# A change to a kernel

A Trainium2 kernel in raw Bass. Each change is traced through the code before it is run; then its result is given, and at the end why.

## The inputs

From the reference program:

~~~python
kernel_name = 'mk_xattn_ffn_d1_seqx_r2_4f4bd9'
~~~

The reference program's inputs, by name, type and shape:

~~~text
x: float32 [8, 512, 2048]
ctx_4096: float32 [8, 512, 2048]
L0_ffn_A_w: float32 [512, 2048]
L0_ffn_B_w: float32 [2048, 512]
L0_ffn_Wq_w: float32 [16, 2048]
L0_ffn_keys: float32 [64, 16]
~~~

## The kernel

This version passes the check below. Parts that the changes do not touch are left out, as marked.

~~~python
from contextlib import ExitStack
import numpy as np
import concourse.bass as bass
from concourse import mybir
F32 = mybir.dt.float32
F32R = mybir.dt.float32r
ALU = mybir.AluOpType
ACT = mybir.ActivationFunctionType
B, L, D = 8, 512, 2048
P = 128
CH = 512
GPB = D // CH
GROUPS = B * GPB
LT = L // P
CT = CH // P
# ... lines 16 to 18 left out
NFFN, EXPERTS, RANK, RDIM, TOPE = 512, 64, 8, 16, 16
# ... lines 20 to 22 left out
KD = D // P
KN = NFFN // P
# ... lines 25 to 107 left out
def build_program(nc, x, ctx, a_w, b_w, wq_w, keys, tables, out):
    with ExitStack() as st:
# ... lines 110 to 115 left out
        def ps(name, shape):
            return place[0].enter_context(nc.psum_tensor(name, shape, F32))
        def sem(name):
            return st.enter_context(nc.semaphore(name))
        ident, pace = sb("ident", [P, P]), sb("pace", [P, 32])
# ... lines 121 to 133 left out
        e, pick = sb("e", [P, CT, L]), sb("pick", [P, CT, L])
        v_neg[1], v_cyc[1] = sb("v_neg1", [P, 6, CH]), sb("v_cyc1", [P, 6, CH])
        w_hi, w_lo = sb("w_hi", [P, LT, CH], F32R), sb("w_lo", [P, LT, CH], F32R)
# ... lines 137 to 142 left out
        top, exp_top = sb("top", [P, CT, 16]), sb("exp_top", [P, CT, TOPK])
        neg_max, exp_sum, inv_sum = sb("neg_max", [P, CT]), sb("exp_sum", [P, CT]), sb("inv_sum", [P, CT])
        evac_ps = [ps(f"evac{s}", [P, CH]) for s in range(2)]
        lag_ps = [ps(f"lag{s}", [P, L]) for s in range(2)]
        pair_ps = ps("pair", [P, 4, CH])
# ... lines 148 to 154 left out
        xn, xt, xt_full = sb("xn", [P, D]), sb("xt", [P, 2, KD, P], F32R), sb("xt_full", [P, 2, 4, P])
        wq, keys4, q_sb = sb("wq", [P, KD, 32]), sb("keys4", [P, EXPERTS]), sb("q_sb", [P, P])
        best, best_neg, best_exp = sb("best", [P, TOPE]), sb("best_neg", [P, 1]), sb("best_exp", [P, TOPE])
        gate_sum, gate_inv = sb("gate_sum", [P, 1]), sb("gate_inv", [P, 1])
        scores, rest = sb("scores", [P, EXPERTS]), sb("rest", [P, EXPERTS])
        score_exp, gate = sb("score_exp", [P, EXPERTS]), sb("gate", [P, EXPERTS])
        zg = sb("zg", [P, NFFN])
        zt_hi, zt_lo = sb("zt_hi", [P, KN, P], F32R), sb("zt_lo", [P, KN, P], F32R)
        b_in = under("b_in", [P, 4, KN, 512])
        b_lo, b_hi = sb("b_lo", [P, 4, KN, 512], F32R), sb("b_hi", [P, 4, KN, 512], F32R)
# ... lines 165 to 170 stand in the diff
        stat_loaded, stat_used = sem("stat_loaded"), sem("stat_used")
        stat_summed, near_done, var_step = sem("stat_summed"), sem("near_done"), sem("var_step")
        norm_step, root_done, norm_ready = sem("norm_step"), sem("root_done"), sem("norm_ready")
        consts_set, squares_summed = sem("consts_set"), sem("squares_summed")
        x_loaded = [sem(f"x_loaded{n}") for n in range(2)]
        v_loaded, last_loaded, normed = sem("v_loaded"), sem("last_loaded"), sem("normed")
        att_loaded = sem("att_loaded")
        x_half, x_ready, v_half, v_ready = sem("x_half"), sem("x_ready"), sem("v_half"), sem("v_ready")
        evac_ready, evac_act, evac_dve, minus_done = sem("evac_ready"), sem("evac_act"), sem("evac_dve"), sem("minus_done")
        dc_scaled, dc_ready, dc_put = sem("dc_scaled"), sem("dc_ready"), sem("dc_put")
        w_hi_done, w_lo_done = sem("w_hi_done"), sem("w_lo_done")
        pair_ready, prod_ready, add_done = sem("pair_ready"), sem("prod_ready"), sem("add_done")
        lag_ready, cos_copied, lag_folded, low_copied, corr_summed = (
            sem("lag_ready"), sem("cos_copied"), sem("lag_folded"), sem("low_copied"), sem("corr_summed"))
        topk_step, exp_done, inv_done, picked = sem("topk_step"), sem("exp_done"), sem("inv_done"), sem("picked")
        weighted, w_folded, first_folded = sem("weighted"), sem("w_folded"), sem("first_folded")
        even_copied, att_done, stored = sem("even_copied"), sem("att_done"), sem("stored")
        rows_loaded = [[sem(f"rows_loaded{n}_{h}") for h in range(2)] for n in range(RING)]
        small_loaded, xin_loaded, out_stored = sem("small_loaded"), sem("xin_loaded"), sem("out_stored")
        cin_loaded, c_added = sem("cin_loaded"), sem("c_added")
        part_loaded = [sem(f"part_loaded{n}") for n in range(PARTS)]
        part_hi, part_lo = sem("part_hi"), sem("part_lo")
        x2_added, stat2_step, root2_done, norm2_ready = (
            sem("x2_added"), sem("stat2_step"), sem("root2_done"), sem("norm2_ready"))
        xn_ready, tp_ready = sem("xn_ready"), sem("tp_ready")
        tp_hi, tp_lo, tp_full = sem("tp_hi"), sem("tp_lo"), sem("tp_full")
# ... lines 197 to 202 stand in the diff
        x_t = x.rearrange("b (j p) d -> b p j d", p=P)
        ctx_t = ctx.rearrange("b (j p) d -> b p j d", p=P)
# ... lines 205 to 212 left out
        def at_group(arr, k, r, off):
            q, later = quarter(r, off)
# ... lines 215 to 220 stand in the diff
            return isinstance(i, int) and i == n
        def evac_cyc(i, n):
# ... lines 223 to 225 left out
        def evac_wt(i, n):
            return 12 * i + 4 + n - (8 if is_step(i, GROUPS) else 0)
        def pair_x(i, n):
            return n if is_step(i, 0) else 8 * i - 6 + n
        def pair_w(i, n):
            return 8 * i - 4 + n - (2 if is_step(i, GROUPS) else 0)
        def pair_out(i, n):
            return 8 * i + n - (2 if is_step(i, GROUPS) else 0)
        def prod_x(i, n):
            return n if is_step(i, 0) else 6 * i - 4 + n
        def prod_w(i, n):
            return 6 * i - 2 + n - (2 if is_step(i, GROUPS) else 0)
# ... lines 238 to 246 left out
        def folded_of(g, t):
            return first_folded if g == GROUPS - 1 and t < 2 else w_folded
        NORM_OPS = 5
        NORM_STEPS = LT + 1
        def steps(body):
            for i in range(GROUPS + 1):
                k, r = (i - 3) // GPB, (i - 3) % GPB
                body(k, r, i < GROUPS, i >= 1, i + 1 < GROUPS, k + 2 < B)
# ... lines 255 to 261 left out
        def tile_count(k, j):
# ... lines 263 to 268 stand in the diff
            return not (isinstance(u, int) and u + 2 >= TT)
# ... lines 270 to 281 left out
        def _(sp):
# ... lines 283 to 303 left out
            sp.dma_start(ident[:], tables["ident"]).then_inc(tables_loaded, 16)
            sp.dma_start(r_f[:, 0:4, :].rearrange("p n c -> p (n c)"), tables["wts"]).then_inc(tables_loaded, 16)
            sp.dma_start(back[:].rearrange("p n m -> p (n m)"), tables["back"]).then_inc(tables_loaded, 16)
            def body(k, r, a, b, f, s):
# ... lines 308 to 333 left out
                if b:
                    sp.wait_ge(att_done, i)
# ... lines 336 to 341 left out
            def load_others(k, j, h):
                t = RING * k + j
                if not (is_step(t, 0) and h == 0):
                    sp.wait_ge(c_added, 2 * t + h)
                sp.dma_start(cin[:], at_tile(out_halves, RING * k + partner(j))[:, HALVES[h]]).then_inc(cin_loaded, 16)
                if not (is_step(t, 0) and h == 0):
                    sp.wait_ge(x2_added, 2 * t + h)
                sp.dma_start(xin[:], at_tile(x_halves, t)[:, HALVES[h]]).then_inc(xin_loaded, 16)
# ... lines 350 to 353 left out
            def last_group(i):
# ... lines 355 to 369 left out
                load_others(0, 0, 1)
# ... lines 371 to 373 left out
                load_others(0, 1, 0)
            def last_step(i):
# ... lines 376 to 378 left out
                load_others(0, 1, 1)
# ... lines 380 to 382 left out
                sp.wait_ge(pair_ready, pair_w(i, 3) + 1)
# ... lines 384 to 393 stand in the diff
            def tile_step(u, k, r, a, b, f):
                if later_tile(u) and not (isinstance(u, int) and u < 2):
                    sp.wait_ge(out_stored, 16 * (2 * u - 2))
                    load_rows(k, 3 + r, 1)
                if later_tile(u) and b:
                    load_others(k, 3 + r, 1)
                if later_tile(u + 1):
                    load_others(k, 4 + r, 0)
                if is_step(u, 1):
                    sp.wait_ge(stored, 16 * GROUPS)
# ... lines 404 to 412 left out
        def _(pe):
# ... lines 414 to 417 left out
            def turn_tile(t, q):
# ... lines 419 to 428 stand in the diff
                    if q == 0:
                        pe.wait_ge(small_loaded, 32)
                elif q == 0:
                    pe.wait_ge(sc_copied, t)
                    pe.wait_ge(q_copied, t)
                pe.wait_ge(tp_full, tp_at(t, q) + 1)
                for j in range(4):
                    last = nc.tensor.matmul(sc_ps[32 * j:32 * j + 32, 0:P], wq[:, 4 * q + j, :], xt_full[:, q % 2, j, :],
                                            start=q == 0, stop=q == 3)
                last.then_inc(q_ready, 1)
            pe.wait_ge(fwd_loaded, 32)
            def body(k, r, a, b, f, s):
                i = 4 * k + 3 + r
                v = att_sb if is_step(i, 1) else vf
                def ctx_cyclic():
                    pe.wait_ge(v_ready, i + 1)
                    for n, fold in enumerate((0, 3, 2, 1)):
                        if n < 2:
                            if not is_step(i, 0):
                                pe.wait_ge(picked, CT * (i - 1) + n + 1)
                        else:
                            pe.wait_ge(evac_act, 6 * i + n - 1)
                        nc.tensor.matmul(evac_ps[n % 2][:], fwd[:, n, :], v[:, fold, :], start=True, stop=True).then_inc(evac_ready, 1)
                def x_spectrum(n):
# ... lines 453 to 456 left out
                    elif not is_step(i, 0):
                        if n == 0:
                            pe.wait_ge(even_copied, i - 1)
                        else:
                            pe.wait_ge(att_done, i - 1)
                    for part, (t, fold) in enumerate(((4, 0), (1, 3)) if n == 0 else ((2, 2), (3, 1))):
                        last = nc.tensor.matmul(pair_ps[:, 2 * n + part, :], fwd[:, t, :], xfs[i % 2][:, fold, :], start=True, stop=True)
                    last.then_inc(pair_ready, 1)
                def ctx_negacyclic(blocks):
                    for n in blocks:
# ... lines 467 to 472 left out
                        nc.tensor.matmul(evac_ps[n % 2][:], fwd[:, t, :], v[:, first, :], start=True, stop=False)
                        nc.tensor.matmul(evac_ps[n % 2][:], fwd[:, t + 1, :], v[:, second, :], start=False, stop=True).then_inc(evac_ready, 1)
                def turn_last():
# ... lines 476 to 488 stand in the diff
                        pe.wait_ge(tables_loaded, 16 * 4)
                    if is_step(i, GROUPS):
# ... lines 491 to 493 left out
                    for l in range(LT):
                        if l == 0 and a:
                            pe.wait_ge(evac_act, 6 * i + 6)
                        elif l == 1 and a:
                            pe.wait_ge(prod_ready, prod_x(i, 1) + 1)
                        elif l == 1:
                            pe.wait_ge(att_done, i - 1)
                        elif l == 3 and a:
                            pe.wait_ge(evac_dve, 2 * i + 2)
                        for t in range(CT):
                            last = nc.tensor.transpose(turned(l)[:, t * P:(t + 1) * P], pick[:, t, l * P:(l + 1) * P], ident[:])
                        last.then_inc(evac_ready, 1)
                def lag_share(t, row):
                    cols = (slice(0, P), slice(3 * P + 1, L), slice(P, 2 * P), slice(2 * P, 3 * P + 1))[row]
                    return nc.tensor.matmul(lag_ps[t % 2][:, cols], p_f[:, row, t * P:(t + 1) * P], lags[:, cols],
                                            start=True, stop=True)
                def first_corr():
# ... lines 511 to 514 left out
                    for t in (0, 1):
                        if not is_step(i, 0):
                            pe.wait_ge(picked, CT * (i - 1) + 3 + t)
# ... lines 518 to 529 left out
                def weights_spectrum(n):
# ... lines 531 to 537 left out
                    else:
                        pe.wait_ge(att_done, i - 1)
# ... lines 540 to 542 left out
                    for part, first in sorted(enumerate((cos_in, sin_in)), key=lambda pf: pf[1]):
                        if n == 0:
                            pe.wait_ge(w_lo_done, LT * (i - 1) + first + 2)
                        for h in range(2):
                            t = 4 * blk + 2 * part + h
                            last = split_mm(pair_ps[:, 2 * (n % 2) + part, :], wts_hi[:, t, :], wts_lo[:, t, :],
                                            w_hi[:, first + h, :], w_lo[:, first + h, :], h == 0, h == 1)
                    last.then_inc(pair_ready, 1)
# ... lines 551 to 587 left out
                if b:
# ... lines 589 to 597 left out
                    if is_step(i, GROUPS):
                        turn_tile(0, 2)
# ... lines 600 to 604 left out
                    if is_step(i, GROUPS):
                        turn_tile(0, 3)
                        queries(0, 1)
                    pe.wait_ge(add_done, prod_w(i, 3) + 1)
                    out_row(2, 2)
# ... lines 610 to 615 stand in the diff
                if b:
                    if is_step(u, 1):
                        pe.wait_ge(att_done, GROUPS)
                    pe.wait_ge(zg_ready, u)
                    for m in range(KN):
                        last = nc.tensor.transpose(zt_ps[:, m, :], zg[:, m * P:(m + 1) * P], ident[:])
                    last.then_inc(zt_ready, 1)
                if a:
                    pe.wait_ge(tp_hi, tp_at(u, 3) + 1)
                    pe.wait_ge(tp_lo, tp_at(u, 3) + 1)
                    for kt in range(KD):
# ... lines 627 to 638 stand in the diff
                        pe.wait_ge(part_lo, PARTS)
                    if not (is_step(u, 1) and q < 2):
                        pe.wait_ge(out_taken, out_at(u - 1, q) - 1)
                    for m in range(KN):
# ... lines 643 to 664 stand in the diff
        @block.vector
        def _(dve):
# ... lines 667 to 696 left out
            def first_fold():
                xf = xfs[0]
                for n in range(2):
                    dve.wait_ge(normed, 2 * n + 2)
                    nc.vector.tensor_tensor(half_fold[:, n, :], xf[:, 2 * n, :], xf[:, 2 * n + 1, :], ALU.add)
                    nc.vector.tensor_tensor(half_fold[:, 2 + n, :], xf[:, 2 * n, :], xf[:, 2 * n + 1, :], ALU.subtract).then_inc(x_half if n else x0_half, 1)
# ... lines 703 to 705 left out
                nc.vector.tensor_tensor(xf[:, 2:4, :], half_fold[:, 0:4:2, :], half_fold[:, 1:4:2, :], ALU.subtract).then_inc(x_ready, 1)
# ... lines 707 to 710 left out
            for q, buf in enumerate((e[:], pick[:], p_f[:], r_f[:, 4:8, :])):
# ... lines 712 to 720 left out
            def part_low(n):
                dve.wait_ge(part_hi, n + 1)
                nc.vector.tensor_tensor(part_of(n, a_lo, b_lo), part_of(n, a_in, b_in), part_of(n, a_hi, b_hi).bitcast(F32),
                                        ALU.subtract).then_inc(part_lo, 1)
# ... lines 725 to 731 stand in the diff
                for q in (2 * h, 2 * h + 1):
                    nc.vector.bn_stats(bn_x2[:, q, :], rows[slot][:, q * 512:(q + 1) * 512]).then_inc(stat2_step, 1)
            def tile_mean(t):
                hold(stat2_step, 9 * t + 4)
                nc.vector.bn_aggr(mean2, bn_x2.rearrange("p g s -> p (g s)")).then_inc(stat2_step, 1)
                dve.wait_ge(stat2_step, 9 * t + 5)
                nc.vector.tensor_scalar(root2, mean2[:, 1:2], EPS, None, ALU.add).then_inc(stat2_step, 1)
            def tile_normalizer(t):
                col = bass.ds(t, 1)
                dve.wait_ge(root2_done, t + 1)
                nc.vector.reciprocal(near2, near2).then_inc(stat2_step, 1)
                dve.wait_ge(stat2_step, 9 * t + 7)
                nc.vector.tensor_tensor(root2, root2, near2, ALU.mult).then_inc(stat2_step, 1)
                dve.wait_ge(stat2_step, 9 * t + 8)
                nc.vector.scalar_tensor_tensor(root2, root2, -0.5, near2, ALU.mult, ALU.mult).then_inc(stat2_step, 1)
                dve.wait_ge(stat2_step, 9 * t + 9)
                nc.vector.scalar_tensor_tensor(rstd2[:, col], root2, 1.5, near2, ALU.add, ALU.mult).then_inc(norm2_ready, 1)
                dve.wait_ge(norm2_ready, 2 * t + 1)
                nc.vector.scalar_tensor_tensor(shift2[:, col], mean2[:, 0:1], -1.0, rstd2[:, col],
                                               ALU.mult, ALU.mult).then_inc(norm2_ready, 1)
            def body(k, r, a, b, f, s):
# ... lines 753 to 772 left out
                def add_constant():
# ... lines 774 to 776 left out
                    nc.vector.tensor_tensor(dc, dc, lag_ps[0][0:1, :], ALU.add).then_inc(dc_ready, 1)
                def sums_of(tiles):
                    for second in (0, 1):
                        for t in tiles:
# ... lines 781 to 783 left out
                            if not second:
                                dve.wait_ge(cos_copied, CT * i + t + 1)
# ... lines 786 to 790 left out
                    for second in (0, 1):
                        for t in tiles:
                            high = lag_ps[t % 2][:].rearrange("p (h s n) -> p h s n", s=2, n=P)[:, :, 0, :]
                            low, total = (e[:, t, h * 2 * P:(h + 1) * 2 * P].rearrange("p (h n) -> p h n", n=P) for h in (1, 0))
                            if not second:
                                dve.wait_ge(low_copied, CT * i + t + 1)
# ... lines 797 to 824 left out
                def choose(t):
# ... lines 826 to 828 left out
                    nc.vector.scalar_tensor_tensor(e[:, t, :], left_in(t), NEG, e[:, t, :],
                                                   ALU.is_equal, ALU.mult).then_inc(picked, 1)
# ... lines 831 to 843 left out
                if a:
# ... lines 845 to 860 left out
                    elif not is_step(i, 1):
                        add_constant()
                        evac_sin(1)
                last_step = is_step(i, GROUPS)
                if b:
                    for l in range(LT):
                        if is_step(i, 1) and l == 1:
                            evac_sin(1)
# ... lines 869 to 875 stand in the diff
                    statistics(stat_in, 2, 2)
                elif a:
                    sums_of((0, 1))
# ... lines 879 to 886 stand in the diff
                        dve.wait_ge(pair_ready, pair_w(i, n) + 1)
# ... lines 888 to 898 left out
                            statistics(att_sb, 3, 3, (0,))
# ... lines 900 to 905 stand in the diff
                    tile_low(0, 1)
                    part_low(2)
                    tile_low(0, 2)
                    half_statistics(1, 1, 0)
                    tile_low(0, 3)
                    part_low(3)
                    half_statistics(1, 1, 1)
                    tile_mean(1)
                    tile_normalizer(1)
# ... lines 915 to 920 left out
                if is_step(i, GROUPS - 1):
                    choose_last()
                if b:
# ... lines 924 to 926 left out
                    nc.vector.tensor_tensor(att_sb[:, 2:4, :], att_sb[:, 2:4, :], pair_ps[:, 2:4, :], ALU.subtract).then_inc(att_done, 1)
                if s and r == 2 and k + 2 > 1:
# ... lines 929 to 941 stand in the diff
                    nc.vector.max(best[:, 0:8], scores[:]).then_inc(route_step, 1)
# ... lines 943 to 945 left out
                    hold(route_step, 5 * u + 3)
# ... lines 947 to 959 stand in the diff
                    dve.wait_ge(route_step, 5 * u + 5)
# ... lines 961 to 967 stand in the diff
                        dve.wait_ge(zt_ready, u)
                    nc.vector.tensor_tensor(zg[:].rearrange("p (e r) -> p e r", r=RANK),
                                            z_ps[:].rearrange("p (e r) -> p e r", r=RANK),
                                            gate[:].unsqueeze(2).broadcast_to((P, EXPERTS, RANK)), ALU.mult).then_inc(zg_ready, 1)
                def add_out(q):
                    if b:
                        cols = slice(q * 512, (q + 1) * 512)
# ... lines 975 to 986 stand in the diff
                    half_statistics(u + 2, (r + 3) % RING, 0)
                add_out(1)
# ... lines 989 to 1004 stand in the diff
                    part_low(7)
            each_tile(dve, tile_step)
        @block.scalar
        def _(act):
            def norm(k, r, off, tiles, src=None):
                for j in tiles:
                    t = slice(j, j + 1)
                    part = xfs[(3 + r + off) % 2][:, j, :]
                    nc.scalar.activation(part, part if src is None else src[:, j, :], ACT.Identity, bias=shift[:, t], scale=rstd[:, t]).then_inc(normed, 1)
# ... lines 1014 to 1017 left out
            def row_sums(g):
# ... lines 1019 to 1021 left out
                for j in range(LT):
                    nc.scalar.activation(stat_in[:, j, :], stat_in[:, j, :], ACT.Copy, scale=1.0 / D,
                                         accum_out=sum_x[:, j, g % GPB:g % GPB + 1]).then_inc(stat_summed, 1)
                if g % GPB == 0:
                    act.wait_ge(stat_summed, LT * (g + 1 - GPB))
                    nc.scalar.activation(near_mean[:], sum_x[:, :, 0], ACT.Copy, scale=-float(GPB)).then_inc(near_done, 1)
# ... lines 1028 to 1033 left out
            def root(m):
# ... lines 1035 to 1037 left out
                nc.scalar.activation(mv[:, :, 0], mv[:, :, 0], ACT.Copy, scale=-1.0).then_inc(root_done, 1)
                act.wait_ge(root_done, 3 * m + 1)
                nc.scalar.activation(y[:, :, 1], y[:, :, 0], ACT.Sqrt, scale=-2.0).then_inc(root_done, 1)
            def part_high(n):
                act.wait_ge(part_loaded[n], 16)
                nc.scalar.activation(part_of(n, a_hi, b_hi), part_of(n, a_in, b_in), ACT.Copy).then_inc(part_hi, 1)
            def tile_high(t, q):
                n = tp_at(t, q)
# ... lines 1046 to 1052 stand in the diff
                act.wait_ge(stat2_step, 9 * t + 6)
                nc.scalar.activation(norm_x[1][:, 0, 1:2], norm_x[1][:, 0, 0:1], ACT.Sqrt).then_inc(root2_done, 1)
            def norm_tile(t, slot):
                act.wait_ge(norm2_ready, 2 * t + 2)
                col = bass.ds(t, 1)
                nc.scalar.activation(xn[:], rows[slot][:], ACT.Identity, bias=shift2[:, col],
# ... lines 1059 to 1064 left out
            def body(k, r, a, b, f, s):
                i = 4 * k + 3 + r
                cur, before = (r + 1) % 2, r % 2
                def evac_from(bank, n, dst):
                    act.wait_ge(evac_ready, n + 1)
                    nc.scalar.activation(dst, evac_ps[bank][:], ACT.Copy).then_inc(evac_act, 1)
                def minus(dst, src, n):
                    act.wait_ge(evac_act, n)
                    nc.scalar.activation(dst, src, ACT.Copy, scale=-1.0).then_inc(minus_done, 1)
                def copy_even():
# ... lines 1075 to 1077 left out
                    nc.scalar.activation(att_sb[:, 2:4, :], pair_ps[:, 0:2, :], ACT.Copy).then_inc(even_copied, 1)
                def weigh(g, t):
                    act.wait_ge(inv_done, CT * g + t + 1)
                    act.wait_ge(picked, CT * g + t + 1)
                    nc.scalar.activation(e[:, t, :], e[:, t, :], ACT.Copy, scale=inv_sum[:, t:t + 1]).then_inc(weighted, 1)
                def middle_copy(g, t):
                    both = slice(t, t + 2)
                    act.wait_ge(weighted, CT * g + t + 2)
                    nc.scalar.activation(pick[:, both, 0:L:2 * P], e[:, both, 2 * P::-2 * P], ACT.Copy).then_inc(folded_of(g, t), 1)
# ... lines 1087 to 1089 left out
                def cos_copies(tiles):
                    for t in tiles:
                        act.wait_ge(lag_ready, CT * i + t + 1)
                        nc.scalar.activation(e[:, t, 0:2 * P], lag_ps[t % 2][:, 0:2 * P], ACT.Copy).then_inc(cos_copied, 1)
                def low_copies(tiles):
                    for t in tiles:
                        act.wait_ge(lag_folded, corr_at(i, t, 1))
                        nc.scalar.activation(e[:, t, 2 * P:L].rearrange("p (h n) -> p h n", n=P),
                                             lag_ps[t % 2][:].rearrange("p (h s n) -> p h s n", s=2, n=P)[:, :, 1, :],
                                             ACT.Copy).then_inc(low_copied, 1)
# ... lines 1100 to 1118 left out
                if a:
                    for part in range(2):
                        evac_from(part, evac_cyc(i, 2 + part), v_cyc[cur][:, 3 + part, :])
# ... lines 1122 to 1127 left out
                if is_step(i, 0):
                    norm(k, r, 1, range(LT), pick)
# ... lines 1130 to 1133 left out
                if a:
# ... lines 1135 to 1137 left out
                    if not is_step(i, 0):
                        act.wait_ge(picked, CT * (i - 1) + 3)
                    nc.scalar.activation(lag_ps[0][0:1, :], v_last[0:1, :], ACT.Copy, scale=float(L)).then_inc(dc_scaled, 1)
                    minus(v_neg[cur][:, 2, :], v_neg[cur][:, 0, :], 6 * i + 5)
                    evac_from(0, evac_neg(i, 2), v_neg[cur][:, 3, :])
                    minus(v_neg[cur][:, 5, :], v_neg[cur][:, 3, :], 6 * i + 6)
# ... lines 1144 to 1150 stand in the diff
                    root(k + 2)
                if i + 2 < GROUPS and r != 3 and not is_step(i, 0):
                    norm_inputs(k, r, 2)
                    norm(k, r, 2, range(LT))
                if is_step(i, 0):
                    act.wait_ge(tables_loaded, 16 * 4)
                    nc.scalar.activation(wts_hi[:].rearrange("p n m -> p (n m)"),
                                         r_f[:, 0:4, :].rearrange("p n c -> p (n c)"), ACT.Copy).then_inc(tables_split, 1)
                if i > 1 and i + 2 < GPB * (B - 1):
                    row_sums(i + 2)
                    row_squares(i + 2)
                if i + 2 < GROUPS and r == 3:
# ... lines 1163 to 1171 stand in the diff
                    act.wait_ge(prod_ready, prod_w(i, 1) + 1)
                    norm_tile(0, 0)
                    act.wait_ge(first_folded, W_FOLDS // 2)
                    act.wait_ge(w_folded, W_FOLDS * GROUPS - W_FOLDS // 2)
                    part_high(3)
                if b:
                    act.wait_ge(add_done, prod_w(i, 2) + 1)
                    act.wait_ge(dc_ready, i)
                    nc.scalar.activation(r_f[0:1, 0, :], v_cyc[before][0:1, 0, :], ACT.Copy).then_inc(dc_put, 1)
# ... lines 1181 to 1202 left out
                if is_step(i, GROUPS):
# ... lines 1204 to 1207 left out
                if b and not is_step(i, GROUPS - 1):
                    copy_even()
                if is_step(i, GROUPS):
                    tile_high(0, 3)
            steps(body)
            def tile_step(u, k, r, a, b, f):
                if a:
                    act.wait_ge(q_ready, 4 * u + 4)
                    if b:
                        act.wait_ge(sc_ready, u)
# ... lines 1218 to 1223 stand in the diff
                    act.wait_ge(tp_ready, tp_at(u, 3) + 1)
                    norm_tile(u + 1, (r + 2) % RING)
                if b:
# ... lines 1227 to 1229 left out
                    nc.scalar.activation(zt_hi[:], zt_ps[:], ACT.Copy).then_inc(zt_hi_done, 1)
                def exponentials():
                    act.wait_ge(route_step, 5 * u + 3)
                    if b:
                        act.wait_ge(gate_ready, u)
# ... lines 1235 to 1255 stand in the diff
        @block.gpsimd
        def _(pool):
            def begin_fold_x(g):
                xf = xfs[g % 2]
                pool.wait_ge(normed, LT * g + LT)
                if isinstance(g, int) and g < 3:
# ... lines 1262 to 1267 left out
            def go_on_fold_x(g):
                xf = xfs[g % 2]
                nc.gpsimd.tensor_tensor(half_fold[:, 2:4, :], xf[:, 0:4:2, :], xf[:, 1:4:2, :], ALU.subtract).then_inc(x_half, 1)
            def end_fold_x(g):
# ... lines 1272 to 1274 left out
                nc.gpsimd.tensor_tensor(xf[:, 2:4, :], half_fold[:, 0:4:2, :], half_fold[:, 1:4:2, :], ALU.subtract).then_inc(x_ready, 1)
# ... lines 1276 to 1279 left out
            def end_fold_v(g):
                nc.gpsimd.tensor_tensor(half_fold[:, 2:4, :], vf[:, 0:4:2, :], vf[:, 1:4:2, :], ALU.subtract).then_inc(v_half, 1)
                pool.wait_ge(v_half, g + 1)
                nc.gpsimd.tensor_tensor(vf[:, 0:2, :], half_fold[:, 0:4:2, :], half_fold[:, 1:4:2, :], ALU.add)
                nc.gpsimd.tensor_tensor(vf[:, 2:4, :], half_fold[:, 0:4:2, :], half_fold[:, 1:4:2, :], ALU.subtract).then_inc(v_ready, 1)
# ... lines 1285 to 1287 left out
            def fold_w(g, t):
                pool.wait_ge(weighted, CT * g + t + 1)
# ... lines 1290 to 1293 left out
                nc.gpsimd.tensor_tensor(rests, up, down, ALU.subtract).then_inc(folded_of(g, t), 1)
                if t % 2 == 1:
                    both = slice(t - 1, t + 1)
                    up, down = e[:, both, P:P + 1], e[:, both, 3 * P:3 * P + 1]
                    nc.gpsimd.tensor_tensor(pick[:, both, P:P + 1], up, down, ALU.add).then_inc(folded_of(g, t), 1)
                    nc.gpsimd.tensor_tensor(pick[:, both, 3 * P:3 * P + 1], up, down, ALU.subtract).then_inc(folded_of(g, t), 1)
            def variance(m):
# ... lines 1301 to 1310 left out
                nc.gpsimd.tensor_tensor(var, squares, off_square, ALU.subtract).then_inc(norm_step, LT - 1)
# ... lines 1312 to 1343 left out
            nc.gpsimd.tensor_tensor(first[:, 2:4, :], vf[:, 0:4:2, :], vf[:, 1:4:2, :], ALU.subtract).then_inc(v_half, 1)
# ... lines 1345 to 1428 left out
def kernel(**inputs):
# ... lines 1430 to 1435 left out
    for name in _INS:
        a = _np.ascontiguousarray(laid_out(name, _np.asarray(inputs[name])))
        arrays[f"in_{name}_dram"] = a
        args.append(nc.dram_tensor(f"in_{name}_dram", a.shape, _mybir.dt.from_np(a.dtype), kind="ExternalInput").ap())
# ... lines 1440 to 1446 left out
~~~

## The check

Each version is built for the chip and then run in the instruction-level simulator with its race detector on. The run must end, and the outputs must be finite and agree with the reference within bounds. A version can fail by a data race, a semaphore race, a deadlock, NaN or inf, wrong values, a read of memory that it has not written, or a refusal by the build. The simulator fills memory that was never written with NaN and refuses most reads of bytes that still belong to an earlier tile.

## Change 1, to the kernel above

~~~diff
--- before.py
+++ after.py
@@ -165,6 +165,7 @@
         tp_ps = [ps(f"tp{n}", [P, 4, P]) for n in range(2)]
         z_ps, sc_ps, zt_ps = ps("z", [P, NFFN]), ps("score_sums", [P, 512]), ps("zt", [P, KN, P])
         out_ps = [ps(f"out{n}", [P, 512]) for n in range(2)]
+        tp_ps.append(ps("tp2", [P, 4, P]))
         start_loaded = [sem(f"start_loaded{n}") for n in range(GPB)]
         tables_loaded, fwd_loaded, tables_split, x0_half = (
             sem("tables_loaded"), sem("fwd_loaded"), sem("tables_split"), sem("x0_half"))
@@ -197,6 +198,7 @@
         q_ready, q_copied, sc_ready, sc_copied = sem("q_ready"), sem("q_copied"), sem("sc_ready"), sem("sc_copied")
         route_step, gate_exp, gate_step, gate_ready = (
             sem("route_step"), sem("gate_exp"), sem("gate_step"), sem("gate_ready"))
+        z_begun = sem("z_begun")
         z_ready, zg_ready, zt_ready, zt_hi_done, zt_lo_done = (
             sem("z_ready"), sem("zg_ready"), sem("zt_ready"), sem("zt_hi_done"), sem("zt_lo_done"))
         out_ready, out_taken = sem("out_ready"), sem("out_taken")
@@ -215,6 +217,8 @@
             return arr[bass.ds(k + later, 1), :, :, q * CH:(q + 1) * CH].rearrange("o p j c -> (o p) j c")
         def turned(l):
             return (evac_ps[0][:], pair_ps[:, 2, :], pair_ps[:, 3, :], evac_ps[1][:])[l]
+        def turned_last(l):
+            return (evac_ps[0][:], lag_ps[0][:], lag_ps[1][:], evac_ps[1][:])[l]
         def left_in(t):
             return evac_ps[t][:] if t < 2 else lag_ps[t - 2][:]
         def is_step(i, n):
@@ -263,6 +267,8 @@
             return 16 * (k + j // RING + 1)
         def tp_at(t, q):
             return 4 * t + q
+        def bank_of(t, q):
+            return q % 2 if is_step(t, 0) else (0, 1, 2, 0)[q]
         def out_at(t, q):
             return 4 * t + q
         def later_tile(u):
@@ -384,10 +390,10 @@
                 sp.dma_start(wq[:].rearrange("p m r -> p (m r)"), wq_w).then_inc(small_loaded, 16)
                 sp.dma_start(keys4[:], keys).then_inc(small_loaded, 16)
                 load_part(4)
-                load_others(0, 2, 0)
                 sp.wait_ge(add_done, prod_w(i, 3) + 1)
                 load_part(5)
                 load_part(6)
+                load_others(0, 2, 0)
                 sp.wait_ge(pair_ready, pair_out(i, 1) + 1)
                 load_part(7)
             steps(body)
@@ -419,10 +425,17 @@
                 if q == 0:
                     pe.wait_ge(xn_ready, t + 1)
                 n = tp_at(t, q)
-                if not (isinstance(n, int) and n < 2):
-                    pe.wait_ge(tp_lo, n - 1)
+                if is_step(t, 0):
+                    if q >= 2:
+                        pe.wait_ge(tp_lo, n - 1)
+                elif q == 0:
+                    pe.wait_ge(tp_lo, n)
+                elif q == 3:
+                    pe.wait_ge(tp_lo, n - 2)
+                if is_step(t, 1) and q == 2:
+                    pe.wait_ge(att_done, GROUPS)
                 for m in range(4):
-                    last = nc.tensor.transpose(tp_ps[q % 2][:, m, :], xn[:, (4 * q + m) * P:(4 * q + m + 1) * P], ident[:])
+                    last = nc.tensor.transpose(tp_ps[bank_of(t, q)][:, m, :], xn[:, (4 * q + m) * P:(4 * q + m + 1) * P], ident[:])
                 last.then_inc(tp_ready, 1)
             def queries(t, q):
                 if is_step(t, 0):
@@ -476,13 +489,13 @@
                     pe.wait_ge(first_folded, W_FOLDS // 2)
                     for l in (0, 3, 1, 2):
                         if l == 1:
-                            pe.wait_ge(att_done, i - 1)
+                            pe.wait_ge(picked, CT * GROUPS)
                         for t in (0, 1):
-                            nc.tensor.transpose(turned(l)[:, t * P:(t + 1) * P], pick[:, t, l * P:(l + 1) * P], ident[:])
+                            nc.tensor.transpose(turned_last(l)[:, t * P:(t + 1) * P], pick[:, t, l * P:(l + 1) * P], ident[:])
                     pe.wait_ge(w_folded, W_FOLDS * GROUPS - W_FOLDS // 2)
                     for l in range(LT):
                         for t in (2, 3):
-                            last = nc.tensor.transpose(turned(l)[:, t * P:(t + 1) * P], pick[:, t, l * P:(l + 1) * P], ident[:])
+                            last = nc.tensor.transpose(turned_last(l)[:, t * P:(t + 1) * P], pick[:, t, l * P:(l + 1) * P], ident[:])
                         last.then_inc(evac_ready, 1)
                 def turn_weights():
                     if is_step(i, 1):
@@ -610,6 +623,9 @@
                     out_row(3, 2).then_inc(pair_ready, 1)
             steps(body)
             def tile_step(u, k, r, a, b, f):
+                def score_experts():
+                    pe.wait_ge(q_copied, u + 1)
+                    nc.tensor.matmul(sc_ps[:, P:P + EXPERTS], q_sb[:], keys4[:], start=True, stop=True).then_inc(sc_ready, 1)
                 if a:
                     queries(u, 2)
                     queries(u, 3)
@@ -627,12 +643,17 @@
                         if is_step(u, 0) and kt % 4 == 0:
                             pe.wait_ge(part_hi, kt // 4 + 1)
                             pe.wait_ge(part_lo, kt // 4 + 1)
-                        if kt == 4:
-                            pe.wait_ge(q_copied, u + 1)
-                            nc.tensor.matmul(sc_ps[:, P:P + EXPERTS], q_sb[:], keys4[:], start=True, stop=True).then_inc(sc_ready, 1)
+                        if is_step(u, 0) and kt == 4:
+                            score_experts()
                         last = split_mm(z_ps[:], xt[:, 0, kt, :], xt[:, 1, kt, :], a_hi[:, kt, :], a_lo[:, kt, :],
                                         kt == 0, kt == KD - 1)
+                        if is_step(u, 0) and kt == 11:
+                            last.then_inc(z_begun, 1)
+                            turn_tile(1, 0)
+                            turn_tile(1, 1)
                     last.then_inc(z_ready, 1)
+                    if b:
+                        score_experts()
                 def out_bank(q):
                     if is_step(u, 1) and q == 0:
                         pe.wait_ge(part_hi, PARTS)
@@ -643,22 +664,21 @@
                         last = split_mm(out_ps[q % 2][:], zt_hi[:, m, :], zt_lo[:, m, :],
                                         b_hi[:, q, m, :], b_lo[:, q, m, :], m == 0, m == KN - 1)
                     last.then_inc(out_ready, 1)
-                if f:
+                if f and not is_step(u, 0):
                     turn_tile(u + 1, 0)
                     turn_tile(u + 1, 1)
+                if f:
+                    turn_tile(u + 1, 2)
                 if b:
                     pe.wait_ge(zt_hi_done, u)
                     pe.wait_ge(zt_lo_done, u)
                     out_bank(0)
                 if f:
-                    turn_tile(u + 1, 2)
                     queries(u + 1, 0)
-                if b:
-                    out_bank(1)
-                if f:
                     turn_tile(u + 1, 3)
                     queries(u + 1, 1)
                 if b:
+                    out_bank(1)
                     out_bank(2)
                     out_bank(3)
             each_tile(pe, tile_step)
@@ -725,7 +745,7 @@
             def tile_low(t, q):
                 dve.wait_ge(tp_hi, tp_at(t, q) + 1)
                 part = slice(4 * q, 4 * q + 4)
-                nc.vector.tensor_tensor(xt[:, 1, part, :], tp_ps[q % 2][:], xt[:, 0, part, :].bitcast(F32),
+                nc.vector.tensor_tensor(xt[:, 1, part, :], tp_ps[bank_of(t, q)][:], xt[:, 0, part, :].bitcast(F32),
                                         ALU.subtract).then_inc(tp_lo, 1)
             def half_statistics(t, slot, h):
                 dve.wait_ge(x2_added, 2 * t + h + 1)
@@ -869,7 +889,7 @@
                         if is_step(i, 1) and l == 3:
                             add_constant()
                         dve.wait_ge(w_hi_done, LT * (i - 1) + l + 1)
-                        nc.vector.tensor_tensor(w_lo[:, l, :], turned(l), w_hi[:, l, :].bitcast(F32),
+                        nc.vector.tensor_tensor(w_lo[:, l, :], (turned_last if last_step else turned)(l), w_hi[:, l, :].bitcast(F32),
                                                 ALU.subtract).then_inc(w_lo_done, 1)
                 if is_step(i, 1):
                     dve.wait_ge(stat_loaded, 48)
@@ -879,8 +899,9 @@
                 if is_step(i, 0):
                     evac_sin(1)
                 if last_step:
-                    tile_normalizer(0)
-                    part_low(0)
+                    half_statistics(0, 0, 0)
+                    half_statistics(0, 0, 1)
+                    tile_mean(0)
                 if b:
                     for n in range(4):
                         blk = W_BLOCKS[n]
@@ -900,6 +921,9 @@
                         if is_step(i, 1) and n == 1:
                             statistics(att_sb, 3, 3, (1, 2, 3))
                             sums_of((0, 1))
+                        if last_step and n == 1:
+                            tile_normalizer(0)
+                            part_low(0)
                 if last_step:
                     part_low(1)
                     tile_low(0, 0)
@@ -929,13 +953,9 @@
                     later_sums(k + 2)
                 if a and not is_step(i, GROUPS - 1):
                     choose_last()
-                if is_step(i, GROUPS - 1):
-                    half_statistics(0, 0, 0)
-                    half_statistics(0, 0, 1)
-                    tile_mean(0)
             steps(body)
             def tile_step(u, k, r, a, b, f):
-                if a:
+                def route():
                     dve.wait_ge(sc_ready, u + 1)
                     nc.vector.tensor_copy(scores[:], sc_ps[:, P:P + EXPERTS]).then_inc(sc_copied, 1)
                     hold(sc_copied, u + 1)
@@ -947,13 +967,7 @@
                     nc.vector.max(best[:, 8:16], rest[:]).then_inc(route_step, 1)
                     hold(route_step, 5 * u + 4)
                     nc.vector.match_replace(rest[:], best[:, 8:16], rest[:], NEG).then_inc(route_step, 1)
-                if not b:
-                    tile_low(u + 1, 0)
-                    tile_low(u + 1, 1)
-                if b:
-                    dve.wait_ge(zt_hi_done, u)
-                    nc.vector.tensor_tensor(zt_lo[:], zt_ps[:], zt_hi[:].bitcast(F32), ALU.subtract).then_inc(zt_lo_done, 1)
-                if a:
+                def gate_z():
                     dve.wait_ge(gate_exp, 2 * u + 2)
                     nc.vector.reciprocal(gate_inv[:], gate_sum[:]).then_inc(gate_step, 1)
                     dve.wait_ge(gate_step, 2 * u + 1)
@@ -961,7 +975,8 @@
                     nc.vector.tensor_scalar(gate[:], rest[:], NEG, gate_inv[:], ALU.is_equal, ALU.mult).then_inc(gate_step, 1)
                     dve.wait_ge(gate_step, 2 * u + 2)
                     nc.vector.tensor_tensor(gate[:], gate[:], score_exp[:], ALU.mult).then_inc(gate_ready, 1)
-                if a:
+                    if not b:
+                        tile_low(u + 1, 0)
                     dve.wait_ge(gate_ready, u + 1)
                     dve.wait_ge(z_ready, u + 1)
                     if b:
@@ -975,12 +990,23 @@
                         dve.wait_ge(out_ready, out_at(u - 1, q) + 1)
                         nc.vector.scalar_tensor_tensor(rows[r][:, cols], out_ps[q % 2][:], SCALING, rows[r][:, cols],
                                                        ALU.mult, ALU.add).then_inc(out_taken, 1)
+                if b:
+                    dve.wait_ge(zt_hi_done, u)
+                    nc.vector.tensor_tensor(zt_lo[:], zt_ps[:], zt_hi[:].bitcast(F32), ALU.subtract).then_inc(zt_lo_done, 1)
+                if a:
+                    route()
+                if not b:
+                    part_low(4)
+                if not b:
+                    gate_z()
                 if f and b:
                     tile_low(u + 1, 0)
                     tile_low(u + 1, 1)
                 if not b:
-                    part_low(4)
+                    tile_low(u + 1, 1)
                 add_out(0)
+                if a and b:
+                    gate_z()
                 if f:
                     tile_low(u + 1, 2)
                 if b and later_tile(u):
@@ -989,16 +1015,14 @@
                 if f:
                     tile_low(u + 1, 3)
                 if not b:
+                    part_low(5)
+                    part_low(6)
                     half_statistics(u + 2, (r + 3) % RING, 0)
                 if later_tile(u):
                     half_statistics(u + 2, (r + 3) % RING, 1)
                     tile_mean(u + 2)
-                if not b:
-                    part_low(5)
                 add_out(2)
                 add_out(3)
-                if not b:
-                    part_low(6)
                 if later_tile(u):
                     tile_normalizer(u + 2)
                 if not b:
@@ -1046,7 +1070,7 @@
                 if not (isinstance(n, int) and n < 2):
                     act.wait_ge(q_ready, n - 1)
                 act.wait_ge(tp_ready, n + 1)
-                nc.scalar.activation(xt_full[:, q % 2, :, :], tp_ps[q % 2][:], ACT.Copy).then_inc(tp_full, 1)
+                nc.scalar.activation(xt_full[:, q % 2, :, :], tp_ps[bank_of(t, q)][:], ACT.Copy).then_inc(tp_full, 1)
                 act.wait_ge(tp_full, n + 1)
                 nc.scalar.activation(xt[:, 0, 4 * q:4 * q + 4, :], xt_full[:, q % 2, :, :], ACT.Copy).then_inc(tp_hi, 1)
             def tile_root(t):
@@ -1144,7 +1168,7 @@
                 if b:
                     for l in range(LT):
                         act.wait_ge(evac_ready, evac_wt(i, l) + 1)
-                        nc.scalar.activation(w_hi[:, l, :], turned(l), ACT.Copy).then_inc(w_hi_done, 1)
+                        nc.scalar.activation(w_hi[:, l, :], (turned_last if is_step(i, GROUPS) else turned)(l), ACT.Copy).then_inc(w_hi_done, 1)
                 if a:
                     lag_copies((0, 1))
                 if s and r == 3:
@@ -1163,9 +1187,9 @@
                     norm_inputs(k, r, 2)
                     norm(k, r, 2, range(LT))
                 if is_step(i, GROUPS):
-                    tile_root(0)
                     act.wait_ge(prod_ready, prod_w(i - 1, 3) + 1)
                     part_high(0)
+                    tile_root(0)
                     part_high(1)
                     act.wait_ge(lag_ready, CT * GROUPS)
                     part_high(2)
@@ -1218,6 +1242,8 @@
                     nc.scalar.activation(q_sb[:], sc_ps[:, 0:P], ACT.Copy).then_inc(q_copied, 1)
                 if not b:
                     act.wait_ge(pair_ready, pair_out(GROUPS, 1) + 1)
+                    part_high(4)
+                    part_high(5)
                 if isinstance(u, int) and u < 2:
                     tile_root(u + 1)
                 if f and a:
@@ -1235,21 +1261,23 @@
                     nc.scalar.activation(score_exp[:], scores[:], ACT.Exp, bias=best_neg[:]).then_inc(gate_exp, 1)
                     act.wait_ge(route_step, 5 * u + 4)
                     nc.scalar.activation(best_exp[:], best[:], ACT.Exp, bias=best_neg[:], accum_out=gate_sum[:]).then_inc(gate_exp, 1)
-                if a and b:
+                if not b:
                     exponentials()
                 if f:
                     for q in range(4):
-                        if q == 0 and a:
+                        if q == 0 and not b:
+                            act.wait_ge(z_begun, 1)
+                        if q == (0 if b else 2) and a:
                             act.wait_ge(z_ready, u + 1)
+                        if b and q == 2:
+                            exponentials()
                         tile_high(u + 1, q)
-                        if not b and q == 1:
-                            exponentials()
-                            part_high(4)
                 if not b:
-                    part_high(5)
                     act.wait_ge(stored, 16 * GROUPS)
                     part_high(6)
                     part_high(7)
+                if a and not f:
+                    exponentials()
                 if later_tile(u) and not is_step(u, 0):
                     tile_root(u + 2)
             each_tile(act, tile_step)
~~~

### Trace

1. Hunks in order.
- 165: adds PSUM tensor `tp2`, [P,4,P] fp32, one bank.
- 197: adds semaphore `z_begun`.
- 215: adds `turned_last`, which uses evac0, lag0, lag1, evac1.
- 263: adds `bank_of`, (0,1,2,0) for tiles after 0.
- 384: SP issues `load_others(0, 2, 0)` after parts 5 and 6.
- 419: new `tp_lo` waits in `turn_tile`, plus `att_done` at tile 1, q 2.
- 476: `turn_last` moves from pair 2, 3 to lag 0, 1 and waits on `picked`.
- 610 to 643: PE tile order. `score_experts` comes after z for u>=1, tile 1 is turned inside z of tile 0, and `out_bank(1)` comes later.
- 725, 869, 1046, 1144: readers follow the new bank names.
- 879 to 929: tile 0 statistics move into the last body, and the normalizer after n==1.
- 929 to 1016: DVE tile order.
- 1163 to 1261: ACT order, with parts 4 and 5 and `exponentials` moved.

2. PSUM space. The tile phase had tp 2, z 1, score 1, zt 1 (4*128 fp32 = 2 KiB) and out 2, which is 7 banks; tp2 makes 8, the limit. The body phase holds evac 2, lag 2 and pair 4, also 8. Lines 148 to 154, where the two sets change over, are left out. In allocation order tp0/tp1 lie on evac, z on lag0, score on lag1, zt/out0/out1 on pair 0 to 2, and tp2 on pair 3.

3. Is pair 3 free at tp2's first write? That write is `turn_tile(1, 2)`, behind `pe.wait_ge(att_done, GROUPS)`. The last reader of pair 2 and 3 is the subtract that increments `att_done`. Ordered.

4. Reuse of the tp banks. Tile 1: q 0 waits `tp_lo` 4, so all of tile 0 is read and banks 0 and 1 are both free for q 0 and q 1. q 3 uses bank 0 and waits n-2 = 5, which is `tile_low(1, 0)`. Tile 5: q 0 waits 20, all of tile 4; q 3 waits 21. `tile_low` follows `tp_hi`, which follows the `tp_full` copy, so `tp_lo` covers both readers. Tile 0 keeps n-1 for q 2 and 3. A register-valued t makes `is_step` false, which selects the three-bank branch as needed.

5. `turned_last`. Who last reads lag0/lag1 before l==1? `choose` reads `left_in(t)`, which is `lag_ps[t - 2]` for t 2 and 3, and increments `picked`; the wait is `CT * GROUPS`, every choose. ACT's lag copies precede the sums that precede choosing. The writes of the row in `lag_ps[0][0:1, :]` are under `if a`, absent at i = GROUPS. DVE and ACT both switch to `turned_last` at that step.

6. The removed `att_done, i - 1` wait also guarded pair 0 to 3 for the spectra that follow. `weights_spectrum` prints `else: pe.wait_ge(att_done, i - 1)`; the branch condition is left out. Since the last step has no x spectrum of its own, the else is the branch that fits it at n 1. Score sums overwrite lag1 in `queries(0, 0)`. Before that, `weights_spectrum(0)` waits `w_lo_done` at `LT * (i - 1) + first + 2`, which with first 2 is all four rows. z on lag0 comes later still.

7. Tile 0 statistics on DVE: 4 bn_stats, then aggr and add, give `stat2_step` 6. ACT does `part_high(0)`, then `tile_root(0)` waits 6. DVE then multiplies n 0 and 1 and runs `tile_normalizer(0)` on `root2_done` 1. ACT later waits `prod_w(i, 1) + 1`, then `norm_tile(0, 0)` waits `norm2_ready` 2. No cycle: PE's products n 0 and 1 need none of this. The count reaches 9 before `half_statistics(1, 1, 0)`, so the 9*t scheme holds.

8. ACT tile 0: `part_high(4)` and `part_high(5)` now precede `tile_root(1)`. DVE's `tile_normalizer(1)` stands before the `att_done` subtract and waits `root2_done` 2. So `att_done` GROUPS now depends on parts 4 and 5 being loaded. SP issues part 4 after `pair_w(i, 3)` and part 5 after `add_done, prod_w(i, 3) + 1`; both precede the final output rows. `load_others(0, 2, 0)` now follows them, and waits `c_added` and `x2_added` at 4, tile 1's second half. That half is already needed by `half_statistics(1, 1, 1)`. Pool's order is left out; nothing printed makes `add_done` need tile 2's load.

9. Could early writes of `b_hi` parts 4 and 5 overlap live bytes? They follow the wait `pair_out(GROUPS, 1) + 1`, the end of the output rows. Parts 6 and 7 keep `stored`, which guards the store of the attention rows. The placement of `b_hi` is left out; the printed waits show no conflict.

10. PE inside z of tile 0. At kt 11 `z_begun` rises on that matmul, and then `turn_tile(1, 0)` waits `xn_ready` 2 and `tp_lo` 4. ACT makes xn of tile 1 after `tp_ready` 4 and before `exponentials`. `exponentials` waits for `route`, which waits `sc_ready`, raised at kt 4. Nothing ACT needs before xn lies past kt 11. The transposes use tp banks, so z's accumulation bits in its own bank stay (the Trainium skill's PSUM page: `first_mm` clears only the bank holding the output).

11. Is `xt` overwritten while z(0) still reads it? `tile_high(1, 0)` and `(1, 1)` write slices 0 to 7 after `z_begun`, which covers kt 0 to 11. q 2 waits `z_ready` 1. `tile_low` writes the low half behind `tp_hi`. PE matmuls complete in program order by the TensorE page, so the count covers earlier kt.

12. DVE tile 0: `route`, `part_low(4)` (`part_hi` 5), `gate_z` with `gate_exp` 2. Inside it `tile_low(1, 0)` needs ACT's q 0, after `z_begun`. Then come zg, lows 1, 2, 3, parts 5 and 6. q 2 on ACT needs `q_ready` 5, which is `queries(1, 0)`, needing `sc_copied` 1 and `tp_full` 5. q 3 needs `turn_tile(1, 3)`, needing `tp_lo` 5. `part_low(6)` needs `stored`, which needs `att_done`. `tile_normalizer(2)` waits ACT tile 1's root, after `q_ready` 8; PE's queries reach 8 without DVE's later work. Then `part_low(7)` releases `out_bank(0)` of tile 1.

13. Middle tile u=5. PE: queries 2 and 3, zt, z, score, turns 0 to 2, `out_bank(0)`, queries 0, turn 3, queries 1, then banks 1 to 3. DVE: zt_lo, route, lows 0 and 1, `add_out(0)`, `gate_z`, low 2, the first `half_statistics`, `add_out(1)`, low 3, then the rest. ACT: highs 0 and 1 need `q_ready` 23 and 24, both given; then exponentials, then 2 and 3. Turn 3 needs `tile_low(6, 0)`, issued before `add_out(0)`. `out_bank(2)` waits `out_taken` 17, given by `add_out(0)`. No cycle.

14. Shared score bank: the later `score_experts` waits `q_copied` u+1; `queries(u+1, 0)` waits `sc_copied` u+1. Query sums of tile u end before the score matmul starts, so its flag clears no open group. zg of tile u waits `z_ready` and `zt_ready`; the next z comes after `zg_ready`. `rest` and `scores` are rewritten only after `gate_z` of the previous tile, which waited `gate_exp`.

15. Last tiles: at u=TT-1 f is false, so ACT's `if a and not f` gives `exponentials`, and DVE does `route`, `add_out(0)`, `gate_z`. At u=TT only zt and the outputs run. Each tile gets exactly one `exponentials`.

16. Nothing found fails. The riskiest new access is tp2 on the last attention bank, closed by `pe.wait_ge(att_done, GROUPS)`; next is the early refill of `xt`, closed by `z_begun` at kt 11. What remains is risk in the left-out placement and Pool lines. Forecast: it should pass.

Verdict before the run: it passes the check (chance of passing: 80 in 100).

### Result

The version passed the check.

## Why change 1 passed

A near version read memory that it had not written, or went out of bounds:

~~~text
RuntimeError: Attempt to read data for psum tensor tp2 (id: 13) accessed memory that's potentially conflicting with
  - pair (line 117, 
~~~

From that version to this one:

~~~diff
--- before.py
+++ after.py
@@ -668,4 +668,5 @@
                     turn_tile(u + 1, 0)
                     turn_tile(u + 1, 1)
+                if f:
                     turn_tile(u + 1, 2)
                 if b:
~~~

The new bank is the weak point. `bank_of` sends quarter 2 of every tile after tile 0 to `tp2`, and the near run's message shows `tp2` sharing memory with `pair`. The printed order of allocation makes it likely the last of pair's four banks.

For tile 1, the `if f and not is_step(u, 0):` block is skipped at u = 0, because quarters 0 and 1 are already turned inside z. Quarter 2 must still be turned there. The separate `if f:` before `turn_tile(u + 1, 2)` does that, and `pe.wait_ge(att_done, GROUPS)` holds the write until the attention subtract has read `pair`.

The near version lacks that `if f:`, so `turn_tile(1, 2)` is never issued. `tp_ready` then counts 4 for tile 0, 5 and 6 for quarters 0 and 1, and 7 for quarter 3. ACT's `tile_high(1, 2)` waits for `tp_at(1, 2) + 1`, which is 7. Quarter 3's increment therefore lets it read `tp2`, which PE has not written and which still belongs to `pair`. That is the message. The deciding rule, that most reads of bytes that still belong to an earlier tensor are refused, is the checker's.

On a chip. No chip run of this version is shown, and a pass in the simulator leaves that open.

The trace in hindsight. Step 1's "tile 1 is turned inside z of tile 0" holds only for quarters 0 and 1. Step 3 decides the memory question with the `att_done` wait, but it takes the write by `turn_tile(1, 2)` as given. No step follows the separate `if f:` that issues it at u = 0, and that line is what the near run tests. Step 13's "turns 0 to 2" covers only a middle tile. The counts in steps 4, 7, 12 and 13 recompute: 20 and 21, 6 and 9, 5, and 17. The bank placement in step 2, the branch in step 6, the placement in step 9 and Pool's order in step 8 rested on left-out lines. The pass settles these doubts for the checker, and the message confirms that `tp2` lies on `pair`.

To carry over. When a guard is added to skip work already issued for the first trip, check that each statement under it is really issued elsewhere for that trip. A counting semaphore can be met by the next producer, so the reader may find its own bank unwritten.
